# A change to a kernel

A Trainium2 kernel in Tile. Each change is traced through the code before it is run; then its result is given, and at the end why.

## The inputs

From the reference program:

~~~python
kernel_name = 'mk_macaron_d1_jaxref_r4_75b678'
_drawn_inputs = setup_inputs
def setup_inputs(seed: int=0):
    np.random.seed(seed)
    _w = jnp.asarray
    def _L0_attn_setup():
        import jax, jax.numpy as jnp
        import numpy as np
        D_MODEL = 256
        D_K = 256
        B = 4
        T = 512
        key = jax.random.key(seed)
        k_x, k_q, k_k, k_v = jax.random.split(key, 4)
        s = 1.0 / np.sqrt(D_MODEL)
        return {'x': jax.random.normal(k_x, (B, T, D_MODEL), dtype=jnp.float32), 'Wq': jax.random.normal(k_q, (D_MODEL, D_K), dtype=jnp.float32) * s, 'Wk': jax.random.normal(k_k, (D_MODEL, D_K), dtype=jnp.float32) * s, 'Wv': jax.random.normal(k_v, (D_MODEL, D_K), dtype=jnp.float32) * s}
    _L0_attn_in = _L0_attn_setup()
    def _L0_ffn_setup():
        import jax, jax.numpy as jnp
        import numpy as np
        BLOCK = 16
        _GRID = jnp.array([0.0, 0.5, 1.0, 1.5, 2.0, 3.0, 4.0, 6.0], dtype=jnp.float32)
        _MID = jnp.array([0.25, 0.75, 1.25, 1.75, 2.5, 3.5, 5.0], dtype=jnp.float32)
        def fp4_quant_dequant(x):
            shape = x.shape
            xb = x.reshape(shape[:-1] + (shape[-1] // BLOCK, BLOCK))
            scale = jnp.max(jnp.abs(xb), axis=-1, keepdims=True) / 6.0
            scale = jnp.maximum(scale, jnp.float32(1e-12))
            xn = xb / scale
            idx = jnp.searchsorted(_MID, jnp.abs(xn))
            q = _GRID[idx] * jnp.sign(xn) * scale
            return q.reshape(shape)
        def fp4_linear(x, w):
            xq = fp4_quant_dequant(x)
            wq = fp4_quant_dequant(w)
            return jnp.einsum('bsk,nk->bsn', xq, wq)
        key = jax.random.key(seed)
        k1, k2, k3, k4 = jax.random.split(key, 4)
        H, I = (256, 704)
        x = jax.random.normal(k1, (4, 1024, H), dtype=jnp.float32)
        w_gate = jax.random.normal(k2, (I, H), dtype=jnp.float32) * 0.02
        w_up = jax.random.normal(k3, (I, H), dtype=jnp.float32) * 0.02
        w_down = jax.random.normal(k4, (H, I), dtype=jnp.float32) * 0.02
        return {'x': x, 'w_gate': w_gate, 'w_up': w_up, 'w_down': w_down}
    _L0_ffn_in = _L0_ffn_setup()
    _d = {'L0_attn_x': _L0_attn_in['x'], 'L0_attn_Wq': _L0_attn_in['Wq'], 'L0_attn_Wk': _L0_attn_in['Wk'], 'L0_attn_Wv': _L0_attn_in['Wv'], 'L0_ffn_w_gate': _L0_ffn_in['w_gate'], 'L0_ffn_w_up': _L0_ffn_in['w_up'], 'L0_ffn_w_down': _L0_ffn_in['w_down']}
    _x0 = _d['L0_attn_x']
    _d['L0_attn_x'] = jax.random.normal(jax.random.fold_in(jax.random.key(seed), 1), (4, 2048, 256), dtype=_x0.dtype)
    del _x0
    return _d
def setup_inputs(seed=0):
    import zlib
    import numpy as np
    out = dict(_drawn_inputs(seed))
    spreads = {}
    factors = {}
    for name, (base, spread) in spreads.items():
        noise = np.random.default_rng([zlib.crc32(name.encode()), seed]).standard_normal(out[name].shape)
        drawn = base * np.exp(spread * noise) if base else spread * noise
        out[name] = jnp.asarray(drawn.astype(out[name].dtype))
    for name, factor in factors.items():
        out[name] = (out[name] * factor).astype(out[name].dtype)
    return out
~~~

## The kernel

This version passes the check below.

~~~python
from contextlib import ExitStack
import concourse.bass as bass
import concourse.tile as tile
from concourse import bass_isa, mybir
from concourse._compat import with_exitstack
F32 = mybir.dt.float32
F16 = mybir.dt.float16
BF16 = mybir.dt.bfloat16
I32 = mybir.dt.int32
U16 = mybir.dt.uint16
AF = mybir.ActivationFunctionType
ALU = mybir.AluOpType
AX = mybir.AxisListType
PSUM = bass.MemoryType.PSUM
P = 128
D = 256
DF = 704
BLK = 16
XB = D // BLK
HB = DF // BLK
UH = DF // 2
G = 512
TPG = G // P
PPG = G // (2 * P)
NKD = 17
PB = 8
DOWN = 2.0**-14
NUDGE = 1.0 + 3.0 * 2.0**-10
ROUND = 1.5 * 2.0**32
UPB = 1.0 + 2.0**-22
FIX = 1.0 - 2.0**-21
C6 = UPB / 6.0
CLAMP = 1e-12 * UPB
EXPO = 0x7F800000
LN2 = 0.6931471805599453
def upper(ap):
    return ap.bitcast(BF16).rearrange("p (n two) -> p n two", two=2)[:, :, 1]
@with_exitstack
def macaron(ctx: ExitStack, tc: tile.TileContext, x, wqT, wkT, wv, wgu, wdn, out):
    nc = tc.nc
    V, S, T, GP, SY = nc.vector, nc.scalar, nc.tensor, nc.gpsimd, nc.sync
    B, N, _ = x.shape
    NG = N // G
    NPR = N // (2 * P)
    const = ctx.enter_context(tc.tile_pool(name="const", bufs=1))
    wguT = const.tile([P, 2, 2, 2 * DF], F16, name="wguT")
    wdT = const.tile([P, 2, NKD, P], F16, name="wdT")
    a16 = const.tile([P, 2, 2, D], F16, name="a16")
    wv16 = const.tile([P, 2, 2, D], F16, name="wv16")
    mask = const.tile([P, P], F32, name="mask")
    mhalf = const.tile([P, 2], F32, name="mhalf")
    GP.memset(mhalf, -0.5)
    GP.memset(mask, 0.0)
    GP.affine_select(
        out=mask, in_=mask, pattern=[[-1, P]], compare_op=ALU.is_ge, fill=-3.0e38,
        base=0, channel_multiplier=1,
    )
    MX_G, MX_U, MX_D, MX_V, MX_A = range(5)
    mx = const.tile([P, 5], F32, name="mx")
    ma = const.tile([P, 5], F32, name="ma")
    eb = const.tile([P, 5], F32, name="eb")
    cw = const.tile([P, 5], F32, name="cw")
    cgu = const.tile([P, 2], F32, name="cgu")
    icu = const.tile([P, 1], F32, name="icu")
    kd = const.tile([P, 1], F32, name="kd")
    ksc = const.tile([P, 2], F32, name="ksc")
    kv = const.tile([P, 1], F32, name="kv")
    def quads(lo, hi):
        while lo < hi:
            c, p0 = divmod(lo, P)
            p1 = min(p0 + {0: 128, 32: 32, 64: 64, 96: 32}[p0], p0 + hi - lo)
            yield c, p0, p1
            lo += p1 - p0
    wp = ctx.enter_context(tc.tile_pool(name="wprep", bufs=1)) if False else None
    with tc.tile_pool(name="wprep", bufs=1) as wp, tc.tile_pool(
        name="wps", bufs=2, space=PSUM
    ) as wps:
        qt = wp.tile([P, 2, D], F32, name="qt")
        kt = wp.tile([P, 2, D], F32, name="kt")
        vt = wp.tile([P, 2, D], F32, name="vt")
        gu = wp.tile([P, 11, D], F32, name="gu")
        dn = wp.tile([P, 2, DF], F32, name="dn")
        S.dma_start(gu, wgu.rearrange("(c p) d -> p c d", p=P))
        SY.dma_start(qt, wqT.rearrange("(c p) d -> p c d", p=P))
        SY.dma_start(kt, wkT.rearrange("(c p) d -> p c d", p=P))
        S.dma_start(dn, wdn.rearrange("(c p) d -> p c d", p=P))
        SY.dma_start(vt, wv.rearrange("(c p) d -> p c d", p=P))
        at = wp.tile([P, 2, D], F32, name="at")
        for m in range(2):
            pa = wps.tile([P, D], F32, name="pa")
            for c in range(2):
                T.matmul(pa, qt[:, c, m * P : (m + 1) * P], kt[:, c, :], start=c == 0, stop=c == 1)
            S.copy(at[:, m, :], pa)
        gbm = wp.tile([P, 11, XB], F32, name="gbm")
        dbm = wp.tile([P, 2, HB], F32, name="dbm")
        V.tensor_reduce(
            gbm, gu.rearrange("p r (k b) -> p r b k", b=XB), AX.X, ALU.max, apply_absolute_value=True
        )
        V.tensor_reduce(
            dbm, dn.rearrange("p r (k b) -> p r b k", b=HB), AX.X, ALU.max, apply_absolute_value=True
        )
        rmx = wp.tile([P, 11], F32, name="rmx")
        gmx = wp.tile([P, 2, 11], F32, name="gmx")
        V.memset(gmx, 0.0)
        V.tensor_reduce(rmx, gbm, AX.X, ALU.max)
        for r0 in range(0, 2 * DF, UH):
            for c, p0, p1 in quads(r0, r0 + UH):
                V.tensor_copy(gmx[p0:p1, (r0 // UH) % 2, c : c + 1], rmx[p0:p1, c : c + 1])
        V.tensor_reduce(mx[:, 0:2], gmx, AX.X, ALU.max)
        V.tensor_reduce(mx[:, MX_D : MX_D + 1], dbm, AX.XY, ALU.max)
        V.tensor_reduce(mx[:, MX_V : MX_V + 1], vt, AX.XY, ALU.max, apply_absolute_value=True)
        V.tensor_reduce(mx[:, MX_A : MX_A + 1], at, AX.XY, ALU.max, apply_absolute_value=True)
        GP.partition_all_reduce(ma, mx, P, bass_isa.ReduceOp.max)
        V.tensor_scalar(ma[:, :MX_V], ma[:, :MX_V], 6.0 * CLAMP, None, ALU.max)
        V.tensor_scalar(ma[:, MX_V:], ma[:, MX_V:], 1e-30, None, ALU.max)
        V.tensor_scalar(eb.bitcast(I32), ma.bitcast(I32), EXPO, None, ALU.bitwise_and)
        V.tensor_scalar(cw.bitcast(I32), eb.bitcast(I32), EXPO, None, ALU.bitwise_xor)
        V.tensor_scalar(cgu, eb[:, 0:2], 2.0**-20 * FIX, None, ALU.mult)
        V.reciprocal(icu, cgu[:, 1:2])
        V.tensor_scalar(icu, icu, CLAMP, None, ALU.mult)
        V.tensor_tensor(kd, cgu[:, 1:2], eb[:, MX_D : MX_D + 1], ALU.mult)
        V.tensor_scalar(kd, kd, 2.0**-21 * FIX, None, ALU.mult)
        V.tensor_scalar(ksc[:, 0:1], eb[:, MX_A : MX_A + 1], 2.0**-21, None, ALU.mult)
        V.tensor_scalar(ksc[:, 1:2], eb[:, MX_A : MX_A + 1], -(2.0**-21), None, ALU.mult)
        V.tensor_scalar(kv, eb[:, MX_V : MX_V + 1], 2.0**-6, None, ALU.mult)
        def quantise(w, bm, rsc, nr, nb, dst):
            n = nb * BLK
            sx = wp.tile([P, nr, nb], F32, name=f"wsx{nb}")
            inv = wp.tile([P, nr, nb], F32, name=f"winv{nb}")
            f = wp.tile([P, nr, n], F16, name=f"wf{nb}")
            V.tensor_scalar(sx, bm, C6, CLAMP, ALU.mult, ALU.max)
            V.reciprocal(inv, sx)
            V.tensor_tensor(sx, sx, rsc, ALU.mult)
            V.tensor_scalar(sx, sx, 2.0**24, None, ALU.mult)
            for r in range(nr):
                bc = lambda ap: ap[:, r, None, :].to_broadcast([P, BLK, nb])
                rk = lambda ap: ap.rearrange("p (k b) -> p k b", b=nb)
                V.tensor_tensor(rk(w[:, r, :]), rk(w[:, r, :]), bc(inv), ALU.mult)
                S.activation(f[:, r, :], upper(w[:, r, :]), AF.Copy, scale=DOWN * NUDGE)
                fr = f[:, r, :].bitcast(U16)
                V.tensor_scalar(fr, fr, ROUND, ROUND, ALU.add, ALU.subtract)
                V.tensor_tensor(rk(w[:, r, :]), rk(f[:, r, :]), bc(sx), ALU.mult)
                S.copy(dst[:, r, 0, :], w[:, r, :])
                V.tensor_tensor(dst[:, r, 1, :], w[:, r, :], dst[:, r, 0, :], ALU.subtract)
        rsc = wp.tile([P, 11], F32, name="rsc")
        for r0 in range(0, 2 * DF, UH):
            for c, p0, p1 in quads(r0, r0 + UH):
                V.tensor_copy(rsc[p0:p1, c : c + 1], cw[p0:p1, (r0 // UH) % 2 : (r0 // UH) % 2 + 1])
        gn = wp.tile([P, 11, 2, D], F16, name="gn")
        quantise(gu, gbm, rsc[:, :, None].to_broadcast([P, 11, XB]), 11, XB, gn)
        for c in range(11):
            SY.dma_start_transpose(
                wguT[:, :, :, c * P : (c + 1) * P].rearrange("p a b t -> p (a b) t"),
                gn[:, c, :, :].rearrange("p a d -> p (a d)"),
            )
        dq = wp.tile([P, 2, 2, DF], F16, name="dq")
        quantise(dn, dbm, cw[:, MX_D : MX_D + 1, None].to_broadcast([P, 2, HB]), 2, HB, dq)
        tail = DF - 5 * P
        for m in range(2):
            de = wp.tile([P, 2, P], F16, name="de", bufs=2)
            for a in range(2):
                S.copy(de[:, a, :tail], dq[:, m, a, 5 * P :])
                S.copy(de[:, a, tail:], dq[:, m, a, : P - tail])
            SY.dma_start_transpose(wdT[:, m, 0:5, :], dq[:, m, 0, : 5 * P])
            SY.dma_start_transpose(wdT[:, m, 5:10, :], dq[:, m, 1, : 5 * P])
            SY.dma_start_transpose(wdT[:, m, 10:12, :], de.rearrange("p a t -> p (a t)"))
            SY.dma_start_transpose(wdT[:, m, 12:17, :], dq[:, m, 0, P - tail :])
        cw13 = wp.tile([P, 5], F32, name="cw13")
        V.tensor_scalar(cw13, cw, 2.0**12, None, ALU.mult)
        for w16, w, k in ((a16, at, MX_A), (wv16, vt, MX_V)):
            S.activation(w16[:, 0, :, :], w, AF.Copy, scale=cw13[:, k : k + 1])
            V.scalar_tensor_tensor(
                w16[:, 1, :, :], w, cw13[:, k : k + 1], w16[:, 0, :, :], ALU.mult, ALU.subtract
            )
    xp = ctx.enter_context(tc.tile_pool(name="xp", bufs=2))
    fx = ctx.enter_context(tc.tile_pool(name="fx", bufs=2))
    fh = ctx.enter_context(tc.tile_pool(name="fh", bufs=2))
    sm = ctx.enter_context(tc.tile_pool(name="sm", bufs=4))
    kvp = ctx.enter_context(tc.tile_pool(name="kvp", bufs=5))
    ap_ = ctx.enter_context(tc.tile_pool(name="ap", bufs=2))
    ps_gu = ctx.enter_context(tc.tile_pool(name="ps_gu", bufs=2, space=PSUM))
    ps_sc = ctx.enter_context(tc.tile_pool(name="ps_sc", bufs=2, space=PSUM))
    ps_o = ctx.enter_context(tc.tile_pool(name="ps_o", bufs=2, space=PSUM))
    def layernorm(xt, sums, pre):
        nm = sm.tile([P, 2], F32, name=f"{pre}nm")
        sq = sm.tile([P, 2], F32, name=f"{pre}sq")
        xc = fx.tile([P, 2, D], F32, name=f"{pre}xc")
        junk = fx.tile([P, D], BF16, name=f"{pre}junk", bufs=1)
        S.activation(nm, sums, AF.Copy, scale=-1.0 / D)
        for j in range(2):
            S.activation(xc[:, j, :], xt[:, j, :], AF.Identity, bias=nm[:, j : j + 1])
            S.activation(junk, xc[:, j, :], AF.Square, accum_out=sq[:, j : j + 1])
        ve = sm.tile([P, 2], F32, name=f"{pre}ve")
        rs = sm.tile([P, 2], F32, name=f"{pre}rs")
        r2 = sm.tile([P, 2], F32, name=f"{pre}r2")
        GP.tensor_scalar(ve, sq, 1.0 / D, 1e-5, ALU.mult, ALU.add)
        GP.tensor_tensor(rs, ve, mhalf, ALU.pow)
        GP.tensor_tensor(r2, rs, rs, ALU.mult)
        GP.tensor_tensor(r2, r2, ve, ALU.mult)
        GP.tensor_scalar(r2, r2, -0.5, 1.5, ALU.mult, ALU.add)
        GP.tensor_tensor(rs, rs, r2, ALU.mult)
        return xc, rs
    def ffn_x(xc, rs):
        bm = sm.tile([P, 2, XB], F32, name="xbm")
        V.tensor_reduce(
            bm, xc.rearrange("p j (k b) -> p j b k", b=XB), AX.X, ALU.max, apply_absolute_value=True
        )
        sx = sm.tile([P, 2, XB], F32, name="xs")
        inv = sm.tile([P, 2, XB], F32, name="xinv")
        sh = sm.tile([P, 2, XB], BF16, name="xsh")
        sl = sm.tile([P, 2, XB], F16, name="xsl")
        rb = rs[:, :, None].to_broadcast([P, 2, XB])
        V.tensor_tensor(sx, bm, rb, ALU.mult)
        V.tensor_scalar(sx, sx, C6, CLAMP, ALU.mult, ALU.max)
        V.reciprocal(inv, sx)
        V.tensor_tensor(inv, inv, rb, ALU.mult)
        S.activation(sh, sx, AF.Copy, scale=2.0**23)
        V.scalar_tensor_tensor(sl, sx, 2.0**23, sh, ALU.mult, ALU.subtract)
        xk = xc.rearrange("p j (k b) -> p j k b", b=XB)
        V.tensor_tensor(xk, xk, inv[:, :, None, :].to_broadcast([P, 2, BLK, XB]), ALU.mult)
        f = fx.tile([P, 2, D], F16, name="xf")
        fl = f.rearrange("p j d -> p (j d)")
        S.activation(fl, upper(xc.rearrange("p j d -> p (j d)")), AF.Copy, scale=DOWN * NUDGE)
        V.tensor_scalar(fl.bitcast(U16), fl.bitcast(U16), ROUND, ROUND, ALU.add, ALU.subtract)
        q = fx.tile([P, 2, 2, BLK, XB], F16, name="xq")
        gk = f.rearrange("p j (k b) -> p j k b", b=XB)
        for a, sc in ((0, sh), (1, sl)):
            V.tensor_tensor(q[:, :, a], gk, sc[:, :, None, :].to_broadcast([P, 2, BLK, XB]), ALU.mult)
        qT = fx.tile([P, 8, P], F16, name="xqT")
        SY.dma_start_transpose(qT, q.rearrange("p j h k b -> p (j h k b)"))
        return qT
    def ffn_gu(qT):
        h = fh.tile([P, 2, DF], F32, name="h")
        for j in range(2):
            for u in range(2):
                pu = ps_gu.tile([P, 2, 512], F32, name="pu")
                for s in range(2):
                    c0 = (2 * u + s) * UH
                    for c in range(2):
                        for a in range(2):
                            T.matmul(
                                pu[:, s, :UH], qT[:, 4 * j + c, :], wguT[:, a, c, c0 : c0 + UH],
                                start=c == 0 and a == 0, stop=False,
                            )
                    for c in range(2):
                        T.matmul(
                            pu[:, s, :UH], qT[:, 4 * j + 2 + c, :], wguT[:, 0, c, c0 : c0 + UH],
                            start=False, stop=c == 1,
                        )
                sg = fh.tile([P, UH], F32, name="sg")
                silu(S.activation(sg, pu[:, 0, :UH], AF.Silu, scale=cgu[:, 0:1]))
                V.tensor_tensor(h[:, j, u * UH : (u + 1) * UH], sg, pu[:, 1, :UH], ALU.mult)
        return h
    def ffn_h(h):
        bm = sm.tile([P, 2, HB], F32, name="hbm")
        sx = sm.tile([P, 2, HB], F32, name="hs")
        inv = sm.tile([P, 2, HB], F32, name="hinv")
        sh = sm.tile([P, 2, HB], BF16, name="hsh")
        sl = sm.tile([P, 2, HB], F16, name="hsl")
        mt = sm.tile([P, 1], F32, name="hmt")
        et = sm.tile([P, 1], F32, name="het")
        pt = sm.tile([P, 1], F32, name="hpt")
        V.tensor_reduce(bm, h.rearrange("p j (k b) -> p j b k", b=HB), AX.X, ALU.max, apply_absolute_value=True)
        V.tensor_scalar(sx, bm, C6, icu, ALU.mult, ALU.max, accum_out=mt)
        V.reciprocal(inv, sx)
        hk = h.rearrange("p j (k b) -> p j k b", b=HB)
        V.tensor_tensor(hk, hk, inv[:, :, None, :].to_broadcast([P, 2, BLK, HB]), ALU.mult)
        V.tensor_scalar(et.bitcast(I32), mt.bitcast(I32), EXPO, None, ALU.bitwise_and)
        V.tensor_scalar(pt.bitcast(I32), et.bitcast(I32), EXPO, None, ALU.bitwise_xor)
        S.activation(pt, pt, AF.Copy, scale=2.0**22)
        S.activation(sh, sx, AF.Copy, scale=pt)
        V.scalar_tensor_tensor(sl, sx, pt, sh, ALU.mult, ALU.subtract)
        S.activation(et, et, AF.Copy, scale=kd)
        f = fh.tile([P, 2, DF], F16, name="hf")
        fl = f.rearrange("p j n -> p (j n)")
        S.activation(fl, upper(h.rearrange("p j n -> p (j n)")), AF.Copy, scale=DOWN * NUDGE)
        V.tensor_scalar(fl.bitcast(U16), fl.bitcast(U16), ROUND, ROUND, ALU.add, ALU.subtract)
        q = fh.tile([P, 2, 2, BLK, HB], F16, name="hq")
        gk = f.rearrange("p j (k b) -> p j k b", b=HB)
        for a, sc in ((0, sh), (1, sl)):
            V.tensor_tensor(q[:, :, a], gk, sc[:, :, None, :].to_broadcast([P, 2, BLK, HB]), ALU.mult)
        hT = fh.tile([P, 2, 11, P], F16, name="hT")
        for j in range(2):
            SY.dma_start_transpose(hT[:, j, :, :], q[:, j].rearrange("p h k b -> p (h k b)"))
        return hT, et
    chunks = [(i, i) for i in range(5)] + [(i, 5 + i) for i in range(5)]
    chunks += [(5, 10), (5, 11)] + [(6 + i, 12 + i) for i in range(5)]
    def ffn_down(hT, et, xt, sums):
        for j in range(2):
            po = ps_o.tile([P, 512], F32, name="po")
            for n, (a, b) in enumerate(chunks):
                T.matmul(
                    po[:, :D].rearrange("p (m o) -> p m o", m=2), hT[:, j, a, :], wdT[:, :, b, :],
                    start=n == 0, stop=n == NKD - 1,
                )
            V.scalar_tensor_tensor(
                xt[:, j, :], po[:, :D], et, xt[:, j, :], ALU.mult, ALU.add, accum_out=sums[:, j : j + 1]
            )
    def attn_x(xc, rs, h0, xT):
        r11 = sm.tile([P, 2], F32, name="r11")
        GP.tensor_scalar(r11, rs, 2.0**11, None, ALU.mult)
        xs = fx.tile([P, 2, 2, D], F16, name="xs")
        for j in range(2):
            S.activation(xs[:, j, 0, :], xc[:, j, :], AF.Copy, scale=r11[:, j : j + 1])
            V.scalar_tensor_tensor(
                xs[:, j, 1, :], xc[:, j, :], r11[:, j : j + 1], xs[:, j, 0, :], ALU.mult, ALU.subtract
            )
            t = h0 + j
            SY.dma_start_transpose(
                xT[:, :, :, t * P : (t + 1) * P].rearrange("p a b t -> p (a b) t"),
                xs[:, j].rearrange("p a d -> p (a d)"),
            )
    def attn_vy(h0, xT, vv, y16):
        for t in range(h0, h0 + 2):
            pv = ps_o.tile([P, 512], F32, name="po")
            for n, (xh, wh) in enumerate(((0, 0), (0, 1), (1, 0))):
                for c in range(2):
                    T.matmul(
                        pv[:, :D], xT[:, xh, c, t * P : (t + 1) * P], wv16[:, wh, c, :],
                        start=n == 0 and c == 0, stop=n == 2 and c == 1,
                    )
            S.activation(vv[:, t, 0, :D], pv[:, :D], AF.Copy, scale=2.0**-18)
            V.scalar_tensor_tensor(vv[:, t, 1, :D], pv[:, :D], 2.0**-18, vv[:, t, 0, :D], ALU.mult, ALU.subtract)
        cols = slice(h0 * P, (h0 + 2) * P)
        py = ps_o.tile([P, 2, D], F32, name="po")
        for m in range(2):
            for n, (ah, xh) in enumerate(((0, 0), (0, 1), (1, 0))):
                for c in range(2):
                    T.matmul(
                        py[:, m, :], a16[:, ah, c, m * P : (m + 1) * P], xT[:, xh, c, cols],
                        start=n == 0 and c == 0, stop=n == 2 and c == 1,
                    )
        S.activation(y16[:, 0], py, AF.Copy, scale=2.0**-18)
        V.scalar_tensor_tensor(y16[:, 1], py, 2.0**-18, y16[:, 0], ALU.mult, ALU.subtract)
    def attn_scores(q, j, xts, y16):
        L = (q + 1) * P
        sc = ap_.tile([P, N], F32, name="sc")
        mc = sm.tile([P, NG + 1], F32, name="mc")
        k = 0
        for s0 in range(0, L, G):
            w = min(G, L - s0)
            ps = ps_sc.tile([P, 512], F32, name="ps")
            for n, (yh, xh) in enumerate(((0, 0), (0, 1), (1, 0))):
                for dc in range(2):
                    T.matmul(
                        ps[:, :w], y16[:, yh, dc, j * P : (j + 1) * P], xts[s0 // G][:, xh, dc, :w],
                        start=n == 0 and dc == 0, stop=n == 2 and dc == 1,
                    )
            f = w if s0 + w < L else w - P
            if f:
                V.tensor_scalar(
                    sc[:, s0 : s0 + f], ps[:, :f], 1.0, None, ALU.mult, ALU.max, accum_out=mc[:, k : k + 1]
                )
                k += 1
            if f < w:
                V.tensor_tensor_reduce(
                    sc[:, L - P : L], ps[:, f:w], mask, 1.0, -3.0e38, ALU.add, ALU.max, accum_out=mc[:, k : k + 1]
                )
                k += 1
        nb = sm.tile([P, 1], F32, name="nb")
        mr = mc[:, 0:1]
        if k > 1:
            mr = sm.tile([P, 1], F32, name="mr")
            V.tensor_reduce(mr, mc[:, :k], AX.X, ALU.max)
        V.tensor_scalar(nb, mr, ksc[:, 1:2], 15.0 * LN2, ALU.mult, ALU.add)
        return sc, nb
    def attn_exp(q, sc, nb):
        L = (q + 1) * P
        softexp(S.activation(sc[:, :L], sc[:, :L], AF.Exp, bias=nb, scale=ksc[:, 0:1]))
        pTs = []
        for s0 in range(0, L // P, PB):
            n = min(PB, L // P - s0)
            pp = ap_.tile([P, 2, PB * P], F16, name="pp", bufs=2)
            pT = ap_.tile([P, 2, PB, P], F16, name="pT", bufs=4)
            es = sc[:, s0 * P : (s0 + n) * P]
            S.copy(pp[:, 0, : n * P], es)
            V.tensor_tensor(pp[:, 1, : n * P], es, pp[:, 0, : n * P], ALU.subtract)
            if n == PB:
                SY.dma_start_transpose(pT.rearrange("p a s q -> p (a s) q"), pp.rearrange("p a s -> p (a s)"))
            else:
                for hl in range(2):
                    SY.dma_start_transpose(pT[:, hl, :n, :], pp[:, hl, : n * P])
            pTs.append(pT)
        return pTs
    def attn_pv(q, pTs, vvs, xt, sums):
        nblk = q + 1
        po = ps_o.tile([P, 512], F32, name="po")
        for s in range(nblk):
            v = vvs[s // TPG]
            pT = pTs[s // PB]
            sb = s % TPG
            i = s % PB
            T.matmul(po[:, : D + 1], pT[:, 0, i, :], v[:, sb, 0, : D + 1], start=s == 0, stop=False)
            T.matmul(po[:, :D], pT[:, 0, i, :], v[:, sb, 1, :D], start=False, stop=False)
            T.matmul(po[:, : D + 1], pT[:, 1, i, :], v[:, sb, 0, : D + 1], start=False, stop=s == nblk - 1)
        rc = sm.tile([P, 1], F32, name="rc")
        V.reciprocal(rc, po[:, D : D + 1])
        V.tensor_tensor(rc, rc, kv, ALU.mult)
        V.scalar_tensor_tensor(xt, po[:, :D], rc, xt, ALU.mult, ALU.add, accum_out=sums)
    last = {"silu": None, "exp": None}
    def nosync(ins, before):
        if before is not None:
            tc.add_manual_dep(
                ins.ins, before.ins.name,
                mybir.DependencyInfo(mybir.DependencyClass.NoSync, mybir.DependencyReason.DATA),
                reason="activation tables",
            )
    def silu(ins):
        nosync(ins, last["exp"])
        last["silu"] = ins
    def softexp(ins):
        nosync(ins, last["silu"])
        last["exp"] = ins
    prs = [(b, p) for b in range(B) for p in range(NPR)]
    nn = len(prs)
    xt, s1, s2, y16s, ln1, lna, ln2, qT1, qT2, h1, h2, hT1, hT2, scs, pTs, xts, vvs = ({} for _ in range(17))
    def rows(ap, n):
        b, p = prs[n]
        return ap[b, p * 2 * P : (p + 1) * 2 * P, :].rearrange("(j p) d -> p j d", p=P)
    def load(n):
        xt[n] = xp.tile([P, 2, D], F32, name="xt", bufs=9)
        SY.dma_start(xt[n], rows(x, n))
    def ln_first(n):
        s0 = sm.tile([P, 2], F32, name="s0")
        junk = fx.tile([P, D], BF16, name="xjunk", bufs=1)
        for j in range(2):
            S.activation(junk, xt[n][:, j, :], AF.Copy, accum_out=s0[:, j : j + 1])
        ln1[n] = layernorm(xt[n], s0, "f")
    def down1(n):
        s1[n] = sm.tile([P, 2], F32, name="s1")
        ffn_down(*hT1.pop(n), xt[n], s1[n])
    def lnattn(n):
        k = n // PPG
        if n % PPG == 0:
            xts[k] = kvp.tile([P, 2, 2, G], F16, name="xT")
            vvs[k] = kvp.tile([P, TPG, 2, D + 2], F16, name="vv")
            GP.memset(vvs[k][:, :, 0, D : D + 1], 1.0)
        attn_x(*layernorm(xt[n], s1[n], "a"), (n % PPG) * 2, xts[k])
    def vy(n):
        k = n // PPG
        y16s[n] = ap_.tile([P, 2, 2, 2 * P], F16, name="y16")
        attn_vy((n % PPG) * 2, xts[k], vvs[k], y16s[n])
    def ks(n):
        b, p = prs[n]
        return [b * NG + i for i in range(p // PPG + 1)]
    def scores(n, j):
        q = 2 * prs[n][1] + j
        scs[n, j] = attn_scores(q, j, [xts[k] for k in ks(n)], y16s[n])
    def exps(n, j):
        pTs[n, j] = attn_exp(2 * prs[n][1] + j, *scs.pop((n, j)))
    def pv(n, j):
        if j == 0:
            s2[n] = sm.tile([P, 2], F32, name="s2")
        attn_pv(2 * prs[n][1] + j, pTs.pop((n, j)), [vvs[k] for k in ks(n)], xt[n][:, j, :], s2[n][:, j : j + 1])
    def down2(n):
        s3 = sm.tile([P, 2], F32, name="s3")
        ffn_down(*hT2.pop(n), xt[n], s3)
        SY.dma_start(rows(out, n), xt[n])
    def at(n, f, *a):
        if 0 <= n < nn:
            f(n, *a)
    def x1(n):
        qT1[n] = ffn_x(*ln1.pop(n))
    def x2(n):
        qT2[n] = ffn_x(*ln2.pop(n))
    def gu1(n):
        h1[n] = ffn_gu(qT1.pop(n))
    def gu2(n):
        h2[n] = ffn_gu(qT2.pop(n))
    def hh1(n):
        hT1[n] = ffn_h(h1.pop(n))
    def hh2(n):
        hT2[n] = ffn_h(h2.pop(n))
    def lnlast(n):
        ln2[n] = layernorm(xt[n], s2[n], "g")
    for n in range(-4, nn + 4):
        at(n + 4, load)
        at(n, scores, 0)
        at(n - 2, x2)
        at(n + 3, ln_first)
        at(n + 2, gu1)
        at(n, exps, 0)
        at(n + 2, hh1)
        at(n - 1, pv, 1)
        at(n - 3, down2)
        at(n + 1, lnattn)
        at(n + 1, vy)
        at(n, scores, 1)
        at(n + 3, x1)
        at(n - 1, lnlast)
        at(n - 2, gu2)
        at(n, exps, 1)
        at(n - 2, hh2)
        at(n, pv, 0)
        at(n + 2, down1)
def _blocked(a, axis):
    import numpy as np
    a = np.moveaxis(np.asarray(a), axis, -1)
    s = a.shape
    a = a.reshape(s[:-1] + (s[-1] // BLK, BLK)).swapaxes(-1, -2).reshape(s)
    return np.ascontiguousarray(np.moveaxis(a, -1, axis))
def _unblocked(a):
    import numpy as np
    s = a.shape
    return np.ascontiguousarray(a.reshape(s[:-1] + (BLK, s[-1] // BLK)).swapaxes(-1, -2).reshape(s))
def layout(L0_attn_x, L0_attn_Wq, L0_attn_Wk, L0_attn_Wv, L0_ffn_w_gate, L0_ffn_w_up, L0_ffn_w_down):
    import numpy as np
    wg = _blocked(_blocked(L0_ffn_w_gate, 0), 1)
    wu = _blocked(_blocked(L0_ffn_w_up, 0), 1)
    return {
        "x": _blocked(L0_attn_x, 2),
        "wqT": np.ascontiguousarray(_blocked(L0_attn_Wq, 0).T),
        "wkT": np.ascontiguousarray(_blocked(L0_attn_Wk, 0).T),
        "wv": _blocked(_blocked(L0_attn_Wv, 0), 1),
        "wgu": np.concatenate([wg[:UH], wu[:UH], wg[UH:], wu[UH:]]),
        "wdn": _blocked(_blocked(L0_ffn_w_down, 0), 1),
    }
def kernel(**inputs):
    import concourse.bacc as bacc
    from concourse.bass_utils import run_bass_kernel_spmd
    arrays = layout(**inputs)
    nc = bacc.Bacc("TRN2", target_bir_lowering=False, num_devices=1)
    aps = {k: nc.dram_tensor(k, a.shape, F32, kind="ExternalInput").ap() for k, a in arrays.items()}
    out = nc.dram_tensor("out", arrays["x"].shape, F32, kind="ExternalOutput").ap()
    with tile.TileContext(nc) as tc:
        macaron(tc, out=out, **aps)
    r = run_bass_kernel_spmd(nc, [arrays], core_ids=[0])
    return _unblocked(r.results[0]["out"])
~~~

## The check

Each version is built for the chip and then run in the instruction-level simulator with its race detector on. The run must end, and the outputs must be finite and agree with the reference within bounds. A version can fail by a data race, a semaphore race, a deadlock, NaN or inf, wrong values, a read of memory that it has not written, or a refusal by the build. The simulator fills memory that was never written with NaN and refuses most reads of bytes that still belong to an earlier tile. Tile gives a tile its slot at its first write; tiles of one tag take their slots in the order in which the code first writes them, while other ready work may be reordered; a deadlock over slots is found when the kernel is built.

## Change 1, to the kernel above

~~~diff
--- before.py
+++ after.py
@@ -24,6 +24,7 @@
 PPG = G // (2 * P)
 NKD = 17
 PB = 8
+FILL = 1
 DOWN = 2.0**-14
 NUDGE = 1.0 + 3.0 * 2.0**-10
 ROUND = 1.5 * 2.0**32
@@ -71,92 +72,103 @@
             p1 = min(p0 + {0: 128, 32: 32, 64: 64, 96: 32}[p0], p0 + hi - lo)
             yield c, p0, p1
             lo += p1 - p0
-    wp = ctx.enter_context(tc.tile_pool(name="wprep", bufs=1)) if False else None
-    with tc.tile_pool(name="wprep", bufs=1) as wp, tc.tile_pool(
-        name="wps", bufs=2, space=PSUM
-    ) as wps:
-        qt = wp.tile([P, 2, D], F32, name="qt")
-        kt = wp.tile([P, 2, D], F32, name="kt")
-        vt = wp.tile([P, 2, D], F32, name="vt")
-        gu = wp.tile([P, 11, D], F32, name="gu")
-        dn = wp.tile([P, 2, DF], F32, name="dn")
-        S.dma_start(gu, wgu.rearrange("(c p) d -> p c d", p=P))
-        SY.dma_start(qt, wqT.rearrange("(c p) d -> p c d", p=P))
-        SY.dma_start(kt, wkT.rearrange("(c p) d -> p c d", p=P))
-        S.dma_start(dn, wdn.rearrange("(c p) d -> p c d", p=P))
-        SY.dma_start(vt, wv.rearrange("(c p) d -> p c d", p=P))
-        at = wp.tile([P, 2, D], F32, name="at")
-        for m in range(2):
-            pa = wps.tile([P, D], F32, name="pa")
-            for c in range(2):
-                T.matmul(pa, qt[:, c, m * P : (m + 1) * P], kt[:, c, :], start=c == 0, stop=c == 1)
-            S.copy(at[:, m, :], pa)
-        gbm = wp.tile([P, 11, XB], F32, name="gbm")
-        dbm = wp.tile([P, 2, HB], F32, name="dbm")
+    xp = ctx.enter_context(tc.tile_pool(name="xp", bufs=2))
+    fx = ctx.enter_context(tc.tile_pool(name="fx", bufs=2))
+    fh = ctx.enter_context(tc.tile_pool(name="fh", bufs=2))
+    sm = ctx.enter_context(tc.tile_pool(name="sm", bufs=4))
+    ps_gu = ctx.enter_context(tc.tile_pool(name="ps_gu", bufs=2, space=PSUM))
+    ps_sc = ctx.enter_context(tc.tile_pool(name="ps_sc", bufs=2, space=PSUM))
+    ps_o = ctx.enter_context(tc.tile_pool(name="ps_o", bufs=2, space=PSUM))
+    wstack = ExitStack()
+    wp = wstack.enter_context(tc.tile_pool(name="wprep", bufs=1))
+    gu = wp.tile([P, 11, D], F32, name="gu")
+    dn = wp.tile([P, 2, DF], F32, name="dn")
+    qt = wp.tile([P, 2, D], F32, name="qt")
+    kt = wp.tile([P, 2, D], F32, name="kt")
+    vt = wp.tile([P, 2, D], F32, name="vt")
+    gbm = wp.tile([P, 11, XB], F32, name="gbm")
+    dbm = wp.tile([P, 2, HB], F32, name="dbm")
+    gparts = [slice(0, 3), slice(3, 6), slice(6, 9), slice(9, 11)]
+    own = const.tile([P, 2, 11], F32, name="own")
+    GP.memset(own, 0.0)
+    for r0 in range(0, 2 * DF, UH):
+        for c, p0, p1 in quads(r0, r0 + UH):
+            GP.memset(own[p0:p1, (r0 // UH) % 2, c : c + 1], 1.0)
+    def load_gu():
+        for c in gparts:
+            SY.dma_start(gu[:, c, :], wgu.rearrange("(c p) d -> p c d", p=P)[:, c, :])
+    def load_rest():
+        SY.dma_start(dn, wdn.rearrange("(c p) d -> p c d", p=P))
+        for t, w in ((qt, wqT), (kt, wkT), (vt, wv)):
+            SY.dma_start(t, w.rearrange("(c p) d -> p c d", p=P))
+    def norms(k, floor):
+        GP.partition_all_reduce(ma[:, k], mx[:, k], P, bass_isa.ReduceOp.max)
+        V.tensor_scalar(ma[:, k], ma[:, k], floor, None, ALU.max)
+        V.tensor_scalar(eb[:, k].bitcast(I32), ma[:, k].bitcast(I32), EXPO, None, ALU.bitwise_and)
+        V.tensor_scalar(cw[:, k].bitcast(I32), eb[:, k].bitcast(I32), EXPO, None, ALU.bitwise_xor)
+    def block_max(bm, w, nb):
         V.tensor_reduce(
-            gbm, gu.rearrange("p r (k b) -> p r b k", b=XB), AX.X, ALU.max, apply_absolute_value=True
+            bm, w.rearrange("p r (k b) -> p r b k", b=nb), AX.X, ALU.max, apply_absolute_value=True
         )
-        V.tensor_reduce(
-            dbm, dn.rearrange("p r (k b) -> p r b k", b=HB), AX.X, ALU.max, apply_absolute_value=True
-        )
-        rmx = wp.tile([P, 11], F32, name="rmx")
-        gmx = wp.tile([P, 2, 11], F32, name="gmx")
-        V.memset(gmx, 0.0)
-        V.tensor_reduce(rmx, gbm, AX.X, ALU.max)
-        for r0 in range(0, 2 * DF, UH):
-            for c, p0, p1 in quads(r0, r0 + UH):
-                V.tensor_copy(gmx[p0:p1, (r0 // UH) % 2, c : c + 1], rmx[p0:p1, c : c + 1])
-        V.tensor_reduce(mx[:, 0:2], gmx, AX.X, ALU.max)
-        V.tensor_reduce(mx[:, MX_D : MX_D + 1], dbm, AX.XY, ALU.max)
-        V.tensor_reduce(mx[:, MX_V : MX_V + 1], vt, AX.XY, ALU.max, apply_absolute_value=True)
-        V.tensor_reduce(mx[:, MX_A : MX_A + 1], at, AX.XY, ALU.max, apply_absolute_value=True)
-        GP.partition_all_reduce(ma, mx, P, bass_isa.ReduceOp.max)
-        V.tensor_scalar(ma[:, :MX_V], ma[:, :MX_V], 6.0 * CLAMP, None, ALU.max)
-        V.tensor_scalar(ma[:, MX_V:], ma[:, MX_V:], 1e-30, None, ALU.max)
-        V.tensor_scalar(eb.bitcast(I32), ma.bitcast(I32), EXPO, None, ALU.bitwise_and)
-        V.tensor_scalar(cw.bitcast(I32), eb.bitcast(I32), EXPO, None, ALU.bitwise_xor)
+    def quantise(w, bm, rsc, nr, nb, parts, dst, done):
+        sx = wp.tile([P, nr, nb], F32, name=f"wsx{nb}")
+        inv = wp.tile([P, nr, nb], F32, name=f"winv{nb}")
+        f = wp.tile([P, nr, nb * BLK], F16, name=f"wf{nb}")
+        V.tensor_scalar(sx, bm, C6, CLAMP, ALU.mult, ALU.max)
+        for r in parts:
+            V.reciprocal(inv[:, r, :], sx[:, r, :])
+            n = r.stop - r.start
+            rk = lambda ap: ap[:, r, :].rearrange("p r (k b) -> p r k b", b=nb)
+            flat = lambda ap: ap[:, r, :].rearrange("p r n -> p (r n)")
+            bc = lambda ap: ap[:, r, None, :].to_broadcast([P, n, BLK, nb])
+            V.tensor_tensor(rk(w), rk(w), bc(inv), ALU.mult)
+            S.activation(flat(f), upper(flat(w)), AF.Copy, scale=DOWN * NUDGE)
+            fr = flat(f).bitcast(U16)
+            V.tensor_scalar(fr, fr, ROUND, ROUND, ALU.add, ALU.subtract)
+        V.tensor_tensor(sx, sx, rsc, ALU.mult)
+        V.tensor_scalar(sx, sx, 2.0**24, None, ALU.mult)
+        for r in parts:
+            n = r.stop - r.start
+            rk = lambda ap: ap[:, r, :].rearrange("p r (k b) -> p r k b", b=nb)
+            bc = lambda ap: ap[:, r, None, :].to_broadcast([P, n, BLK, nb])
+            V.tensor_tensor(rk(w), rk(f), bc(sx), ALU.mult)
+            S.copy(dst[:, r, 0, :], w[:, r, :])
+            ins = V.tensor_tensor(dst[:, r, 1, :], w[:, r, :], dst[:, r, 0, :], ALU.subtract)
+            done(r)
+        return ins
+    def prepare_gu():
+        rmx = wp.tile([P, 2, 11], F32, name="rmx")
+        for c in gparts:
+            block_max(gbm[:, c, :], gu[:, c, :], XB)
+        V.tensor_reduce(rmx[:, 1, :], gbm, AX.X, ALU.max)
+        V.tensor_tensor(rmx[:, 0, :], rmx[:, 1, :], own[:, 0, :], ALU.mult)
+        V.tensor_tensor(rmx[:, 1, :], rmx[:, 1, :], own[:, 1, :], ALU.mult)
+        V.tensor_reduce(mx[:, 0:2], rmx, AX.X, ALU.max)
+        norms(slice(MX_G, MX_U + 1), 6.0 * CLAMP)
         V.tensor_scalar(cgu, eb[:, 0:2], 2.0**-20 * FIX, None, ALU.mult)
         V.reciprocal(icu, cgu[:, 1:2])
         V.tensor_scalar(icu, icu, CLAMP, None, ALU.mult)
+        rsc = wp.tile([P, 11], F32, name="rsc")
+        V.tensor_scalar(rsc, own[:, 1, :], cw[:, 1:2], None, ALU.mult)
+        V.scalar_tensor_tensor(rsc, own[:, 0, :], cw[:, 0:1], rsc, ALU.mult, ALU.add)
+        gn = wp.tile([P, 11, 2, D], F16, name="gn")
+        def done(r):
+            for c in range(r.start, r.stop):
+                SY.dma_start_transpose(
+                    wguT[:, :, :, c * P : (c + 1) * P].rearrange("p a b t -> p (a b) t"),
+                    gn[:, c, :, :].rearrange("p a d -> p (a d)"),
+                )
+        return quantise(gu, gbm, rsc[:, :, None].to_broadcast([P, 11, XB]), 11, XB, gparts, gn, done)
+    def prepare_dn():
+        block_max(dbm, dn, HB)
+        V.tensor_reduce(mx[:, MX_D : MX_D + 1], dbm, AX.XY, ALU.max)
+        norms(slice(MX_D, MX_D + 1), 6.0 * CLAMP)
         V.tensor_tensor(kd, cgu[:, 1:2], eb[:, MX_D : MX_D + 1], ALU.mult)
         V.tensor_scalar(kd, kd, 2.0**-21 * FIX, None, ALU.mult)
-        V.tensor_scalar(ksc[:, 0:1], eb[:, MX_A : MX_A + 1], 2.0**-21, None, ALU.mult)
-        V.tensor_scalar(ksc[:, 1:2], eb[:, MX_A : MX_A + 1], -(2.0**-21), None, ALU.mult)
-        V.tensor_scalar(kv, eb[:, MX_V : MX_V + 1], 2.0**-6, None, ALU.mult)
-        def quantise(w, bm, rsc, nr, nb, dst):
-            n = nb * BLK
-            sx = wp.tile([P, nr, nb], F32, name=f"wsx{nb}")
-            inv = wp.tile([P, nr, nb], F32, name=f"winv{nb}")
-            f = wp.tile([P, nr, n], F16, name=f"wf{nb}")
-            V.tensor_scalar(sx, bm, C6, CLAMP, ALU.mult, ALU.max)
-            V.reciprocal(inv, sx)
-            V.tensor_tensor(sx, sx, rsc, ALU.mult)
-            V.tensor_scalar(sx, sx, 2.0**24, None, ALU.mult)
-            for r in range(nr):
-                bc = lambda ap: ap[:, r, None, :].to_broadcast([P, BLK, nb])
-                rk = lambda ap: ap.rearrange("p (k b) -> p k b", b=nb)
-                V.tensor_tensor(rk(w[:, r, :]), rk(w[:, r, :]), bc(inv), ALU.mult)
-                S.activation(f[:, r, :], upper(w[:, r, :]), AF.Copy, scale=DOWN * NUDGE)
-                fr = f[:, r, :].bitcast(U16)
-                V.tensor_scalar(fr, fr, ROUND, ROUND, ALU.add, ALU.subtract)
-                V.tensor_tensor(rk(w[:, r, :]), rk(f[:, r, :]), bc(sx), ALU.mult)
-                S.copy(dst[:, r, 0, :], w[:, r, :])
-                V.tensor_tensor(dst[:, r, 1, :], w[:, r, :], dst[:, r, 0, :], ALU.subtract)
-        rsc = wp.tile([P, 11], F32, name="rsc")
-        for r0 in range(0, 2 * DF, UH):
-            for c, p0, p1 in quads(r0, r0 + UH):
-                V.tensor_copy(rsc[p0:p1, c : c + 1], cw[p0:p1, (r0 // UH) % 2 : (r0 // UH) % 2 + 1])
-        gn = wp.tile([P, 11, 2, D], F16, name="gn")
-        quantise(gu, gbm, rsc[:, :, None].to_broadcast([P, 11, XB]), 11, XB, gn)
-        for c in range(11):
-            SY.dma_start_transpose(
-                wguT[:, :, :, c * P : (c + 1) * P].rearrange("p a b t -> p (a b) t"),
-                gn[:, c, :, :].rearrange("p a d -> p (a d)"),
-            )
         dq = wp.tile([P, 2, 2, DF], F16, name="dq")
-        quantise(dn, dbm, cw[:, MX_D : MX_D + 1, None].to_broadcast([P, 2, HB]), 2, HB, dq)
         tail = DF - 5 * P
-        for m in range(2):
+        def done(r):
+            m = r.start
             de = wp.tile([P, 2, P], F16, name="de", bufs=2)
             for a in range(2):
                 S.copy(de[:, a, :tail], dq[:, m, a, 5 * P :])
@@ -165,26 +177,30 @@
             SY.dma_start_transpose(wdT[:, m, 5:10, :], dq[:, m, 1, : 5 * P])
             SY.dma_start_transpose(wdT[:, m, 10:12, :], de.rearrange("p a t -> p (a t)"))
             SY.dma_start_transpose(wdT[:, m, 12:17, :], dq[:, m, 0, P - tail :])
-        cw13 = wp.tile([P, 5], F32, name="cw13")
-        V.tensor_scalar(cw13, cw, 2.0**12, None, ALU.mult)
-        for w16, w, k in ((a16, at, MX_A), (wv16, vt, MX_V)):
-            S.activation(w16[:, 0, :, :], w, AF.Copy, scale=cw13[:, k : k + 1])
-            V.scalar_tensor_tensor(
-                w16[:, 1, :, :], w, cw13[:, k : k + 1], w16[:, 0, :, :], ALU.mult, ALU.subtract
-            )
-    xp = ctx.enter_context(tc.tile_pool(name="xp", bufs=2))
-    fx = ctx.enter_context(tc.tile_pool(name="fx", bufs=2))
-    fh = ctx.enter_context(tc.tile_pool(name="fh", bufs=2))
-    sm = ctx.enter_context(tc.tile_pool(name="sm", bufs=4))
-    kvp = ctx.enter_context(tc.tile_pool(name="kvp", bufs=5))
-    ap_ = ctx.enter_context(tc.tile_pool(name="ap", bufs=2))
-    ps_gu = ctx.enter_context(tc.tile_pool(name="ps_gu", bufs=2, space=PSUM))
-    ps_sc = ctx.enter_context(tc.tile_pool(name="ps_sc", bufs=2, space=PSUM))
-    ps_o = ctx.enter_context(tc.tile_pool(name="ps_o", bufs=2, space=PSUM))
+        rsc = cw[:, MX_D : MX_D + 1, None].to_broadcast([P, 2, HB])
+        quantise(dn, dbm, rsc, 2, HB, [slice(0, 1), slice(1, 2)], dq, done)
+    def prepare_attn():
+        at = wp.tile([P, 2, D], F32, name="at")
+        for m in range(2):
+            pa = ps_o.tile([P, 512], F32, name="po")
+            for c in range(2):
+                T.matmul(pa[:, :D], qt[:, c, m * P : (m + 1) * P], kt[:, c, :], start=c == 0, stop=c == 1)
+            S.copy(at[:, m, :], pa[:, :D])
+        V.tensor_reduce(mx[:, MX_V : MX_V + 1], vt, AX.XY, ALU.max, apply_absolute_value=True)
+        V.tensor_reduce(mx[:, MX_A : MX_A + 1], at, AX.XY, ALU.max, apply_absolute_value=True)
+        norms(slice(MX_V, MX_A + 1), 1e-30)
+        V.tensor_scalar(ksc[:, 0:1], eb[:, MX_A : MX_A + 1], 2.0**-21, None, ALU.mult)
+        V.tensor_scalar(ksc[:, 1:2], eb[:, MX_A : MX_A + 1], -(2.0**-21), None, ALU.mult)
+        V.tensor_scalar(kv, eb[:, MX_V : MX_V + 1], 2.0**-6, None, ALU.mult)
+        c13 = wp.tile([P, 2], F32, name="c13")
+        V.tensor_scalar(c13, cw[:, MX_V : MX_A + 1], 2.0**12, None, ALU.mult)
+        for w16, w, k in ((wv16, vt, 0), (a16, at, 1)):
+            S.activation(w16[:, 0, :, :], w, AF.Copy, scale=c13[:, k : k + 1])
+            V.scalar_tensor_tensor(w16[:, 1, :, :], w, c13[:, k : k + 1], w16[:, 0, :, :], ALU.mult, ALU.subtract)
     def layernorm(xt, sums, pre):
         nm = sm.tile([P, 2], F32, name=f"{pre}nm")
         sq = sm.tile([P, 2], F32, name=f"{pre}sq")
-        xc = fx.tile([P, 2, D], F32, name=f"{pre}xc")
+        xc = fx.tile([P, 2, D], F32, name="xc", bufs=4)
         junk = fx.tile([P, D], BF16, name=f"{pre}junk", bufs=1)
         S.activation(nm, sums, AF.Copy, scale=-1.0 / D)
         for j in range(2):
@@ -222,7 +238,7 @@
         fl = f.rearrange("p j d -> p (j d)")
         S.activation(fl, upper(xc.rearrange("p j d -> p (j d)")), AF.Copy, scale=DOWN * NUDGE)
         V.tensor_scalar(fl.bitcast(U16), fl.bitcast(U16), ROUND, ROUND, ALU.add, ALU.subtract)
-        q = fx.tile([P, 2, 2, BLK, XB], F16, name="xq")
+        q = fx.tile([P, 2, 2, BLK, XB], F16, name="xq", bufs=1)
         gk = f.rearrange("p j (k b) -> p j k b", b=XB)
         for a, sc in ((0, sh), (1, sl)):
             V.tensor_tensor(q[:, :, a], gk, sc[:, :, None, :].to_broadcast([P, 2, BLK, XB]), ALU.mult)
@@ -271,11 +287,11 @@
         S.activation(sh, sx, AF.Copy, scale=pt)
         V.scalar_tensor_tensor(sl, sx, pt, sh, ALU.mult, ALU.subtract)
         S.activation(et, et, AF.Copy, scale=kd)
-        f = fh.tile([P, 2, DF], F16, name="hf")
+        f = fh.tile([P, 2, DF], F16, name="hf", bufs=1)
         fl = f.rearrange("p j n -> p (j n)")
         S.activation(fl, upper(h.rearrange("p j n -> p (j n)")), AF.Copy, scale=DOWN * NUDGE)
         V.tensor_scalar(fl.bitcast(U16), fl.bitcast(U16), ROUND, ROUND, ALU.add, ALU.subtract)
-        q = fh.tile([P, 2, 2, BLK, HB], F16, name="hq")
+        q = fh.tile([P, 2, 2, BLK, HB], F16, name="hq", bufs=1)
         gk = f.rearrange("p j (k b) -> p j k b", b=HB)
         for a, sc in ((0, sh), (1, sl)):
             V.tensor_tensor(q[:, :, a], gk, sc[:, :, None, :].to_broadcast([P, 2, BLK, HB]), ALU.mult)
@@ -299,7 +315,7 @@
     def attn_x(xc, rs, h0, xT):
         r11 = sm.tile([P, 2], F32, name="r11")
         GP.tensor_scalar(r11, rs, 2.0**11, None, ALU.mult)
-        xs = fx.tile([P, 2, 2, D], F16, name="xs")
+        xs = fx.tile([P, 2, 2, D], F16, name="xs", bufs=1)
         for j in range(2):
             S.activation(xs[:, j, 0, :], xc[:, j, :], AF.Copy, scale=r11[:, j : j + 1])
             V.scalar_tensor_tensor(
@@ -418,7 +434,7 @@
         b, p = prs[n]
         return ap[b, p * 2 * P : (p + 1) * 2 * P, :].rearrange("(j p) d -> p j d", p=P)
     def load(n):
-        xt[n] = xp.tile([P, 2, D], F32, name="xt", bufs=9)
+        xt[n] = xp.tile([P, 2, D], F32, name="xt", bufs=12)
         SY.dma_start(xt[n], rows(x, n))
     def ln_first(n):
         s0 = sm.tile([P, 2], F32, name="s0")
@@ -473,26 +489,50 @@
         hT2[n] = ffn_h(h2.pop(n))
     def lnlast(n):
         ln2[n] = layernorm(xt[n], s2[n], "g")
-    for n in range(-4, nn + 4):
-        at(n + 4, load)
+    f1 = iter(range(nn))
+    def f1_step():
+        m = next(f1, None)
+        if m is None:
+            return
+        at(m + 2, load)
+        at(m + 1, ln_first)
+        gu1(m)
+        hh1(m)
+        at(m - 1, down1)
+        at(m + 1, x1)
+        if m == nn - 1:
+            down1(m)
+    load(0)
+    load_gu()
+    load(1)
+    load_rest()
+    ln_first(0)
+    x1(0)
+    with tc.issue_after(prepare_gu().ins):
+        f1_step()
+        prepare_dn()
+        f1_step()
+        prepare_attn()
+    wstack.close()
+    kvp = ctx.enter_context(tc.tile_pool(name="kvp", bufs=5))
+    ap_ = ctx.enter_context(tc.tile_pool(name="ap", bufs=2))
+    for n in range(-1, nn + 4):
         at(n, scores, 0)
         at(n - 2, x2)
-        at(n + 3, ln_first)
-        at(n + 2, gu1)
+        f1_step()
         at(n, exps, 0)
-        at(n + 2, hh1)
         at(n - 1, pv, 1)
         at(n - 3, down2)
         at(n + 1, lnattn)
         at(n + 1, vy)
         at(n, scores, 1)
-        at(n + 3, x1)
         at(n - 1, lnlast)
         at(n - 2, gu2)
+        if n < FILL:
+            f1_step()
         at(n, exps, 1)
         at(n - 2, hh2)
         at(n, pv, 0)
-        at(n + 2, down1)
 def _blocked(a, axis):
     import numpy as np
     a = np.moveaxis(np.asarray(a), axis, -1)
@@ -522,7 +562,7 @@
     nc = bacc.Bacc("TRN2", target_bir_lowering=False, num_devices=1)
     aps = {k: nc.dram_tensor(k, a.shape, F32, kind="ExternalInput").ap() for k, a in arrays.items()}
     out = nc.dram_tensor("out", arrays["x"].shape, F32, kind="ExternalOutput").ap()
-    with tile.TileContext(nc) as tc:
+    with tile.TileContext(nc, schedule_with_timeline_sim=True) as tc:
         macaron(tc, out=out, **aps)
     r = run_bass_kernel_spmd(nc, [arrays], core_ids=[0])
     return _unblocked(r.results[0]["out"])
~~~

### Trace

1. Hunks in order.
- `FILL = 1` is added.
- `xp, fx, fh, sm` and the three PSUM pools now open before `wprep`. `wps` is removed, and `wprep` lives in `wstack`.
- New const `own` [P,2,11], set by GpSimd memsets over `quads`.
- Weight loads all move to SY, with `gu` in four parts.
- `norms` is split into three calls on column slices of `ma, mx, eb, cw`.
- `quantise` works on row groups with 4-D patterns and calls `done`.
- `prepare_gu/dn/attn` are new, and `pa` takes tag "po".
- `xc` becomes one tag with bufs=4. `xq, hf, hq, xs` go to bufs=1. `xt` goes to bufs=12.
- `f1_step` is new, followed by a new prologue under `issue_after`. `kvp` and `ap_` open after `wstack.close()`.
- `schedule_with_timeline_sim=True`.

2. PSUM. `pu` is 2 banks × 2, `ps` is 2 and `po` is 2, giving 8 banks. `pa` shares "po" and is freed by `S.copy(at[:, m, :], pa[:, :D])`. `start=c == 0` opens each group, so it fits.

3. SBUF during the prologue, in bytes per partition.
- const: wguT 11264, wdT 8704, a16 2048, wv16 2048, mask 512, small about 500; total 25076.
- xp: 12 × 2048 = 24576.
- fx: xc 8192, four junk tags 2048, xf 2048, xq 2048, xqT 4096, xs 2048; total 20480.
- fh: h 11264, sg 2816, hf 2816, hq 5632, hT 11264; total 33792.
- sm: hbm/hs/hinv 4224, hsh/hsl 1536, xbm/xs/xinv 1536, xsh/xsl 512, about 27 small tags × 4 × 32 = 3500; about 11300.
- wprep: gu 11264, dn 5632, qt/kt/vt/at 8192, gn 11264, dq 5632, wf16 5632, wf44 2816, scales about 3200, de 1024; about 54700.
- The total is near 170 KB, below the roughly 208 KiB that the Trainium skill, "SBUF — State Buffer", gives as usable.

4. SBUF in steady state, with wprep released.
- Base: 25076 + 24576 + 20480 + 33792 + 11300 = 115224.
- kvp: 5 × (4096 + 4128) = 41120.
- ap: sc 16384, pp 8192, pT 16384, y16 4096; total 45056.
- The total is 201400 against about 208 KiB, leaving about 11 KiB.
- The earlier version had 9 xt slots (−6144), six xc slots (+4096), and doubled xq, xs, hf, hq (+12544). It was about 10.5 KB larger, so this version shrinks. This needs `wprep` to be released. It is the last pool opened before `wstack.close()`, so stack order holds.

5. Does `own` reproduce the old copies?
- Row ranges are 0–352, 352–704, 704–1056 and 1056–1408. The boundaries fall at partitions 96, 64 and 32, so `quads` starts are 0/32/64/96.
- Each (partition, c) has exactly one of the two planes set to 1.
- `rmx[:, 0, :]` is computed from `rmx[:, 1, :]` before plane 1 is masked in place. Maxima of absolute values times 0 or 1 match the old zero-filled `gmx`.
- `rsc = own0·cw0 + own1·cw1`, and `cw` is `eb xor EXPO`. With max |w| near 0.09 the exponent field is 123, and xor 255 gives 132, which is finite. The zero term therefore adds exactly 0.
- The memsets overlap the full memset on the same tile, so the write-after-write order is tracked.

6. Are the `norms` slices written before they are read?
- `norms(slice(0,2))` follows `tensor_reduce(mx[:, 0:2], …)`. Slice 2:3 follows the `dbm` reduce. Slice 3:5 follows the `vt` and `at` reduces.
- No instruction reads the whole of `cw` any more. `c13` takes `cw[:, 3:5]`, with column 0 = V paired with `wv16` and column 1 = A paired with `a16`, which is correct.
- The printed lines do not show whether `partition_all_reduce` limits widths of 1 or 2.

7. `quantise`.
- `reciprocal(inv[:, r, :], sx[:, r, :])` runs in the first loop, before `sx` is scaled by `rsc` and 2^24, so the arithmetic is unchanged.
- `bc` gives [P, n, 16, nb] and `rk` gives the same shape. `ffn_h` uses a broadcast of this rank as well.
- `flat` merges contiguous rows. `dst[:, r, 0, :]` is [P, n, D], matching `w[:, r, :]`.
- For `dn`, `m = r.start` is 0 then 1. `done` runs after both planes of its rows are written.
- All transposes stay on SY, so there is one stream.

8. Prologue order.
- Step m=0 does load 2, ln_first 1, gu1(0), hh1(0) and x1(1). `down1(-1)` is skipped.
- gu1(0) reads `wguT` and `cgu`, which `prepare_gu` has written.
- Does hh1(0) read anything from `prepare_dn`? `ffn_h` reads `icu`, which is written in `prepare_gu`. It also runs `S.activation(et, et, AF.Copy, scale=kd)`.
- `kd` is written only by `V.tensor_tensor(kd, cgu[:, 1:2], eb[:, MX_D : MX_D + 1], ALU.mult)` and the next line. Both are now in `prepare_dn`.
- The block reads `f1_step()` and then `prepare_dn()`. The first read of `kd` is therefore traced before its first write.

9. Following that read.
- Dependencies come from access history in trace order. The read has no earlier writer and so waits for none, and the later write becomes a write-after-read behind it.
- `kd` is a const tile with no memset, and it gets its slot at its first write.
- `issue_after` only adds edges to the last `V.tensor_tensor` of `prepare_gu`, which does not touch `kd`.
- No line closes this. hh1(0) reads bytes of `kd` that were never written, on every schedule.
- If the read went through, `et` for pair 0 would be NaN. `down1(0)` in step m=1 would multiply `po` by it into `xt[0]`, and from there into the keys and values of batch 0.
- `wdT` itself is safe, because `down1(0)` comes after `prepare_dn`.

10. Steady loop.
- n=−1 runs m=2 and 3, n=0 runs m=4 and 5, and n≥1 runs m=n+5. `lnattn(n+1)` needs `down1(n+1)`, issued at step n+2, which is done.
- xt: iteration n loads pair n+7 before `down2(n−3)`. The live pairs are n−3..n+7, which is 11 ≤ 12.
- s1 (bufs 4): iteration n writes s1[n+4] before `lnattn(n+1)`. The live tiles are n+1..n+4, exactly 4.
- xc: `lnlast(n−1)` holds one tile until `x2` in the next iteration, and the others are freed within their step. The count stays under 4.
- hT (bufs 2): hT1[m−1] is held at `hh1(m)`, because `down1(m−1)` comes later in the step. hT2[n−3], written by `hh2` in iteration n−1, is held until `down2(n−3)`, which follows `f1_step`. From n=3, `hh1(8)` needs a third slot while hT1[7] and hT2[0] are live.
- Is that a cycle? `down1(7)` needs hT1[7], `et`, `xt` and a "po" slot, and does not need hh1(8)'s transposes. Its "po" write precedes `pv(2,1)` in tag order and follows `pv(2,0)`, which is independent. Reordering can free the slot, so a deadlock is possible but not shown.

11. Weighing. The `kd` read in step 8 is certain, and it is the first fault in program order. The hT pressure is only a possible build deadlock. The builder may refuse the read of a tile that has no slot yet, or the simulator may pass NaN onward. The direct description is a read of unwritten memory, and the version is expected to fail that way at `scale=kd` in hh1(0).

Verdict before the run: it reads memory that it has not written, or goes out of bounds (chance of passing: 3 in 100).

### Result

The version read memory that it had not written, or went out of bounds.

~~~text
RuntimeError: Attempt to read data for sbuf tensor kd_75 (id: 18) accessed memory that's uninitialized
~~~

## Trying a fix

Steps 8 and 9 found this: `kd_75` in the message is the const tile `kd`, read at `scale=kd`. The repair must supply a first read after `prepare_dn`; scaling `et` in `ffn_down` does that and keeps the prologue's order.

~~~diff
--- before.py
+++ after.py
@@ -287,5 +287,4 @@
         S.activation(sh, sx, AF.Copy, scale=pt)
         V.scalar_tensor_tensor(sl, sx, pt, sh, ALU.mult, ALU.subtract)
-        S.activation(et, et, AF.Copy, scale=kd)
         f = fh.tile([P, 2, DF], F16, name="hf", bufs=1)
         fl = f.rearrange("p j n -> p (j n)")
@@ -303,4 +302,5 @@
     chunks += [(5, 10), (5, 11)] + [(6 + i, 12 + i) for i in range(5)]
     def ffn_down(hT, et, xt, sums):
+        S.activation(et, et, AF.Copy, scale=kd)
         for j in range(2):
             po = ps_o.tile([P, 512], F32, name="po")
~~~

`down1(0)` runs in the second `f1_step()`, after `prepare_dn()`, so `kd` is written before any read. Each `et` is still scaled once, after `pt` was taken from it, and lives as long as before. The remaining risks are slots: `hT` wants three of two, and at n=26 five `s1` tiles share four. Their releases depend on nothing blocked, so reordering should free them. A fault hidden behind the first read remains possible. Chance of passing: 84 in 100.

The patched version passed the check.

The run confirms the repair: it cures the fault, and the slot risks named in the forecast did not stop it; it was not run on a chip. No order is added beyond the write of `kd` before its reads, and the change stays whole. The scaling of `et` gives up its early place in `ffn_h`. Calling `prepare_dn()` before the first `f1_step()` would also put the write of `kd` before its first read (not run).

## Why change 1 failed

The deciding rule is Tile's: dependencies follow program order, so a read traced before the tile's first write waits for no write of that tile and meets bytes that the tile has not written. In the original kernel the whole `wprep` block stood before the main loop, and that protected the same line.

A chip would be harmed too (not run): `et` for pair 0 would be scaled by stale SBUF bytes, and the error would reach `xt[0]`.

The trace in hindsight. The forecast was right. Steps 8 and 9 decided it and hold.

Step 3's `sm` and `wprep` totals rest on estimated small tags. Step 6 left the width limits of `partition_all_reduce` to unprinted lines. Step 10 says of `s1` "exactly 4". That fails at n=26, where the step for m=31 also runs `down1(31)`, so `s1[27]` to `s1[31]` make five tiles in trace order. `lnattn(27)` does not depend on `down1(31)`, so reordering can free the slot.

The patched version keeps these pools and the `norms` slices, so both build and run. It also keeps `hT` at two slots with the same steady loop, so step 10's possible deadlock does not occur. The result settles step 11's doubt: the early read itself was stopped as a read of uninitialized memory.

To carry over. When weight preparation is split into functions and interleaved with pipeline steps, list every constant each step reads, scale operands such as `scale=kd` included, and confirm that its writer is called earlier in program order.
